# A change to a kernel

A Trainium2 kernel in raw Bass for eight cores. Each change is traced through the code before it is run; then its result is given, and at the end why.

## The inputs

From the reference program:

~~~python
kernel_name = 'mk_adaln_d1_jaxref_r4_85a4fd'
_drawn_inputs = setup_inputs
def setup_inputs(seed: int=0):
    np.random.seed(seed)
    _w = jnp.asarray
    def _L0_attn_setup():
        import jax, jax.numpy as jnp
        import numpy as np
        B, SQ, H = (2, 512, 512)
        NH = 16
        HN = H // NH
        key = jax.random.key(seed)
        ks = jax.random.split(key, 6)
        query = jax.random.normal(ks[0], (B, SQ, H), dtype=jnp.float32)
        k_in = jax.random.normal(ks[1], (B, SQ, H), dtype=jnp.float32)
        v_in = jax.random.normal(ks[2], (B, SQ, H), dtype=jnp.float32)
        Wqkv = jax.random.normal(ks[3], (3 * H, H), dtype=jnp.float32) * (1.0 / np.sqrt(H))
        Wproj = jax.random.normal(ks[4], (H, H), dtype=jnp.float32) * (1.0 / np.sqrt(H))
        bproj = jnp.zeros((H,), dtype=jnp.float32)
        return {'query': query, 'key': k_in, 'value': v_in, 'Wqkv': Wqkv, 'Wproj': Wproj, 'bproj': bproj}
    _L0_attn_in = _L0_attn_setup()
    def _L0_ffn_setup():
        import jax, jax.numpy as jnp
        import numpy as np
        DIM = 512
        HID = 1408
        ZERO_POINT = 128.0
        def _qlinear(x, wq, scale):
            W = (wq.astype(jnp.float32) - ZERO_POINT) * scale[:, None]
            return jnp.einsum('bsd,hd->bsh', x, W)
        key = jax.random.key(seed)
        ks = jax.random.split(key, 7)
        B, S = (4, 512)
        sg = jax.random.uniform(ks[1], (HID,)) * (0.02 / np.sqrt(DIM)) + 0.0001
        su = jax.random.uniform(ks[3], (HID,)) * (0.02 / np.sqrt(DIM)) + 0.0001
        sd = jax.random.uniform(ks[5], (DIM,)) * (0.02 / np.sqrt(HID)) + 0.0001
        return {'x': jax.random.normal(ks[0], (B, S, DIM), dtype=jnp.float32), 'wq_gate': jax.random.randint(ks[2], (HID, DIM), 0, 64, dtype=jnp.int32), 's_gate': sg, 'wq_up': jax.random.randint(ks[4], (HID, DIM), 0, 64, dtype=jnp.int32), 's_up': su, 'wq_down': jax.random.randint(ks[6], (DIM, HID), 0, 64, dtype=jnp.int32), 's_down': sd}
    _L0_ffn_in = _L0_ffn_setup()
    _L0_c = _w((lambda *s: np.random.randn(*s).astype(np.float32) * 0.05)(2, 512))
    _L0_wmod = _w((lambda *s: np.random.randn(*s).astype(np.float32) * 0.05)(512, 6 * 512) * 512 ** (-0.5))
    _d = {'L0_attn_query': _L0_attn_in['query'], 'L0_attn_key': _L0_attn_in['key'], 'L0_attn_value': _L0_attn_in['value'], 'L0_attn_Wqkv': _L0_attn_in['Wqkv'], 'L0_attn_Wproj': _L0_attn_in['Wproj'], 'L0_attn_bproj': _L0_attn_in['bproj'], 'L0_ffn_wq_gate': _L0_ffn_in['wq_gate'], 'L0_ffn_s_gate': _L0_ffn_in['s_gate'], 'L0_ffn_wq_up': _L0_ffn_in['wq_up'], 'L0_ffn_s_up': _L0_ffn_in['s_up'], 'L0_ffn_wq_down': _L0_ffn_in['wq_down'], 'L0_ffn_s_down': _L0_ffn_in['s_down'], 'L0_c': _L0_c, 'L0_wmod': _L0_wmod}
    _x0 = _d['L0_attn_query']
    _d['L0_attn_query'] = jax.random.normal(jax.random.fold_in(jax.random.key(seed), 1), (2, 1024, 512), dtype=_x0.dtype)
    del _x0
    return _d
def setup_inputs(seed=0):
    import zlib
    import numpy as np
    out = dict(_drawn_inputs(seed))
    spreads = {'L0_attn_bproj': (0.0, 0.334)}
    factors = {'L0_attn_Wqkv': 3.369,
     'L0_attn_Wproj': 3.366,
     'L0_ffn_s_gate': 8.0,
     'L0_ffn_s_up': 8.0,
     'L0_ffn_s_down': 8.0}
    for name, (base, spread) in spreads.items():
        noise = np.random.default_rng([zlib.crc32(name.encode()), seed]).standard_normal(out[name].shape)
        drawn = base * np.exp(spread * noise) if base else spread * noise
        out[name] = jnp.asarray(drawn.astype(out[name].dtype))
    for name, factor in factors.items():
        out[name] = (out[name] * factor).astype(out[name].dtype)
    return out
~~~

## The kernel

This version passes the check below. Parts that the changes do not touch are left out, as marked.

~~~python
import numpy as np
import concourse.bass as bass
import concourse.mybir as mybir
from concourse.bass_utils import run_bass_kernel_spmd
FP32 = mybir.dt.float32
FP32R = mybir.dt.float32r
INT32 = mybir.dt.int32
UINT32 = mybir.dt.uint32
ALU = mybir.AluOpType
ACT = mybir.ActivationFunctionType
AX = mybir.AxisListType
CORES = 8
P = 128
B, SEQ, D = 2, 1024, 512
NTOK = B * SEQ
NH, HD = 16, 32
QUARTERS = CORES // B
OWN = SEQ // QUARTERS
OT = OWN // P
KT = D // P
CH_HEADS = NH // B
HG = P // HD
NHG = CH_HEADS // HG
NG = B * NHG
KV = CH_HEADS * HD
HID = 1408
HT = HID // P
BANK = 512
CH = BANK
NCH = NTOK // CH
CT = CH // P
NKT = SEQ // P
NMOD = 6
CA, SA, GA, GB, CB, SB = range(NMOD)
MOD_COLUMNS = (1, 0, 2, 5, 4, 3)
EPS = 1e-5
# ... lines 37 to 40 left out
USES = [("P", 0, CA), ("S", 0, CA), ("P", 0, SA), ("S", 0, SA), ("K", 0, 0), ("K", 0, 1), ("Q", 0, 0), ("V", 0, 0), ("V", 0, 1),
# ... lines 42 to 47 left out
STACK = len(K_ROWS) * HD
ROUNDS = HG * OT * 2
UNITS = NG * NKT
PAIRS = UNITS // 2
PSLOTS = 4
# ... lines 53 to 58 left out
ROUND_ORDER = [(g, h, qt, half) for b in range(B) for half in range(2)
# ... lines 60 to 72 left out
WP_HI_AT = (1, 2, 3, 4)
# ... lines 74 to 76 left out
def build(nc, x, cT, wmod, wq, wk, wv, wproj, bproj, wg, sg, wu, su, wd, sd, out):
    base = (nc.sbuf_base + 31) // 32 * 32
    mark = [base]
    def place(name, shape, dtype, at=None):
# ... lines 81 to 86 left out
    ident, _ = place("ident", [P, P], FP32)
# ... lines 88 to 94 left out
    modcol, _ = place("modcol", [P, NMOD, KT, B], FP32)
    sg_col, _ = place("sg_col", [P, HT], FP32)
    su_col, _ = place("su_col", [P, HT], FP32)
    stats, _ = place("stats", [P, CT, 6], FP32)
    meanvar, _ = place("meanvar", [P, CT, 2], FP32)
    var_eps, _ = place("var_eps", [P, CT], FP32)
    rstd, _ = place("rstd", [P, CT], FP32)
    spare, _ = place("spare", [P, 1], FP32)
    minus_half, _ = place("minus_half", [P, CT], FP32)
# ... lines 104 to 106 left out
    wmax1, _ = place("wmax1", [P, 1], FP32)
    wmax_row, _ = place("wmax_row", [1, P], FP32)
# ... lines 109 to 112 left out
        t, at = place(f"k_stack{b}", [P, NHG, HG, SEQ], FP32R)
        k_stack.append(t), at_kst.append(at)
        t, at = place(f"q_stack{b}", [P, NHG, HG, OWN], FP32R)
# ... lines 116 to 134 left out
    wp_lo, _ = place("wp_lo", [P, NG, D], FP32R, at=early)
    wp_hi, _ = place("wp_hi", [P, NG, D], FP32R)
# ... lines 137 to 141 left out
    ctx, _ = place("ctx", [P, OWN], FP32)
    rden, _ = place("rden", [P, OWN], FP32)
    ctx_hi, _ = place("ctx_hi", [P, 2, OWN], FP32R)
    ctx_lo, _ = place("ctx_lo", [P, 2, OWN], FP32R)
# ... lines 146 to 153 left out
    x1, _ = place("x1", [P, OT, D], FP32, at=at_kst[0] + 4 * HT * D)
    assert HT * D + OT * D <= NHG * HG * SEQ
    hs, _ = place("hs", [P, 2, HT, OWN], FP32R, at=at_kst[1])
    xs, _ = place("xs", [P, 2, KT, OWN], FP32R, at=at_kst[1] + 8 * HT * OWN)
# ... lines 158 to 160 left out
    x2full, _ = place("x2full", [P, KT, OWN], FP32, at=at_v + 16 * OWN)
    xn2, _ = place("xn2", [P, OT, D], FP32, at=at_wmod)
    yy, _ = place("yy", [P, OT, D], FP32, at=at_wmod + 4 * OT * D)
    S = nc.alloc_psum_tensor("S", [P, HG, BANK], FP32)
    M = nc.alloc_psum_tensor("M", [P, 2, BANK], FP32)
    A = nc.alloc_psum_tensor("A", [P, 2, BANK], FP32)
    def sem(name):
        return nc.alloc_semaphore(name)
    c_loaded, small_loaded, own_loaded, wp_loaded, rows_loaded, stored = (sem(n) for n in (
        "c_loaded", "small_loaded", "own_loaded", "wp_loaded", "rows_loaded", "stored"))
    k_restacked = [sem(f"k_restacked{ch}") for ch in range(NCH)]
    q_restacked = [sem(f"q_restacked{b}") for b in range(B)]
    k_copied = [sem(f"k_copied{ch}") for ch in range(NCH)]
    q_copied = [sem(f"q_copied{b}") for b in range(B)]
    x_loaded = [sem(f"x_loaded{i}") for i in range(2)]
    w_loaded = [sem(f"w_loaded{i}") for i in range(3)]
    wmod_loaded = [sem(f"wmod_loaded{i}") for i in range(2)]
    ffn_loaded = [sem(f"ffn_loaded{j}") for j in range(3)]
    consts_ready, selectors_ready, pool_chain, dve_chain, cond_ready = (sem(n) for n in (
        "consts_ready", "selectors_ready", "pool_chain", "dve_chain", "cond_ready"))
    var_ready, rstd_ready, xn_ready, xT_ready = (sem(n) for n in ("var_ready", "rstd_ready", "xn_ready", "xT_ready"))
    hT_hi_ready, hT_full_ready, hT_lo_ready = (sem(n) for n in ("hT_hi_ready", "hT_full_ready", "hT_lo_ready"))
    w_hi_ready, w_lo_ready = ([sem(f"{n}{i}") for i in range(3)] for n in ("w_hi_ready", "w_lo_ready"))
    use_done, part_hi = sem("use_done"), sem("part_hi")
    bank_free = [sem(f"bank_free{i}") for i in range(2)]
    ones_ready, max_ready, max_done, nmax_ready, m_turned, mrow_ready = (sem(n) for n in (
        "ones_ready", "max_ready", "max_done", "nmax_ready", "m_turned", "mrow_ready"))
    scores_ready, exp_done, pair_done, pv_done, den_done = (sem(n) for n in (
# ... lines 189 to 194 stand in the diff
    wmax_reduced, wmax_spread, wide_ready = (sem(n) for n in ("wmax_reduced", "wmax_spread", "wide_ready"))
    x1_ready, var2_ready, rstd2_ready, xn2_ready, x2T_ready, x2_hi, x2_full, x2_lo, x2_hi_late, x2_full_late, x2_lo_late = (sem(n) for n in (
        "x1_ready", "var2_ready", "rstd2_ready", "xn2_ready", "x2T_ready", "x2_hi", "x2_full", "x2_lo", "x2_hi_late", "x2_full_late", "x2_lo_late"))
    gate_done, up_done, silu_done, gated_ready, h_hi, h_lo, h_lo_last, down_done, y_scaled = (sem(n) for n in (
        "gate_done", "up_done", "silu_done", "gated_ready", "h_hi", "h_lo", "h_lo_last", "down_done", "y_scaled"))
    y_ready = [sem(f"y_ready{tt}") for tt in range(OT)]
    def wait(eng, semaphore, value):
        if value > 0:
            eng.wait_ge(semaphore, value)
    KINDS = ("K", "Q", "V")
# ... lines 205 to 214 left out
    def restack_keys(eng, ch, rows, copied=k_restacked):
        wait_evacuated(eng, ("K", ch, NHG - 1))
        at = ch % (NCH // B) * CH
        for row in rows:
            for h in range(HG):
                to = k_stack[ch // (NCH // B)][HD * row:HD * (row + 1), :, h, at:at + CH]
                of = stage[HD * h:HD * (h + 1), :, K_ROWS[row], :]
                eng.dma_start(to.bitcast(FP32), of.bitcast(FP32)).then_inc(copied[ch], 16)
    def restack_queries(eng, b, rows, copied=q_restacked):
        wait_evacuated(eng, ("Q", b * (NCH // B), 0))
        for row in rows:
            for h in range(HG):
                to = q_stack[b][HD * row:HD * (row + 1), :, h, :]
                of = q_stage[HD * h:HD * (h + 1), Q_ROWS[row], :].rearrange("d (g t) -> d g t", g=NHG)
                eng.dma_start(to.bitcast(FP32), of.bitcast(FP32)).then_inc(copied[b], 16)
# ... lines 230 to 238 left out
        return sum(not direct(before) for before in range(j + 1))
# ... lines 240 to 250 left out
        eng.wait_ge(wide_ready, 1)
        is_wide = eng.value_load(wide[0:1, 0:1])
        with eng.If(is_wide == 0):
            program(weights)
        with eng.Else():
            program(wide_weights)
    def if_wide(eng, program):
        eng.wait_ge(wide_ready, 1)
        is_wide = eng.value_load(wide[0:1, 0:1])
        with eng.If(is_wide != 0):
# ... lines 261 to 271 stand in the diff
    def _(sp):
        def load_x(ch):
            wait(sp, xT_ready, (ch - 1) * KT)
            sp.dma_start(xin[:, ch % 2, :, :], x[ch]).then_inc(x_loaded[ch % 2], 16)
        def load_mod(n):
            wait(sp, use_done, USE_AT[next(use for use in USES if use[0] == "P" and use[2] == n - 2)] + 1 if n >= 2 else 0)
            sp.dma_start(wmod_sb[:, n % 2, :, :], wmod[n]).then_inc(wmod_loaded[n % 2], 16)
        def load_w(part):
            sp.dma_start(w_raw[:, part, :, :], (wk, wq, wv)[part]).then_inc(w_loaded[part], 16)
        sp.dma_start(cond_in[:, :, :], cT).then_inc(c_loaded, 16)
# ... lines 282 to 291 left out
        restack_keys(sp, 0, range(2))
        restack_queries(sp, 0, range(1))
        load_x(3)
        restack_keys(sp, 1, range(2))
        load_mod(CB)
        load_mod(SB)
        restack_keys(sp, 2, range(2))
        restack_queries(sp, 1, range(1))
        sp.wait_ge(xT_ready, 3 * KT)
        sp.dma_start(wp_raw[:, :, :], wproj).then_inc(wp_loaded, 16)
        restack_keys(sp, 3, range(2))
        sp.wait_ge(use_done, len(USES))
        sp.dma_start(ffn_raw[0][:, :], wg).then_inc(ffn_loaded[0], 16)
        sp.dma_start(ffn_raw[1][:, :], wu).then_inc(ffn_loaded[1], 16)
        sp.dma_start(bproj_bc[:, :], bproj.rearrange("(o n) -> o n", o=1).broadcast_to([P, D])).then_inc(rows_loaded, 16)
        sp.dma_start(sd_bc[:, :], sd.rearrange("(o n) -> o n", o=1).broadcast_to([P, D])).then_inc(rows_loaded, 16)
# ... lines 308 to 321 stand in the diff
        def mod_partial(n, bank):
            for kt in range(KT):
                rows = slice(HD * kt, HD * (kt + 1))
                mm = pe.matmul(bank[rows, :], cond[:, kt, :], wmod_sb[:, n % 2, kt, :], start=True, stop=True, tile_position=(0, HD * kt))
            return mm
        def mod_sum(n, bank):
            if n in (GA, GB):
                return pe.matmul(bank, own_row[:, :], partial[:, n % 2, :], start=True, stop=True)
            for jt in range(KT):
                mm = pe.matmul(bank[:, jt * B:(jt + 1) * B], partial[:, n % 2, jt * P:(jt + 1) * P], quarter[:, 0:B], start=True, stop=True)
            return mm
        def turn_x(ch, tiles):
            pe.wait_ge(xn_ready, ch + 1)
            for kt in tiles:
                wait(pe, hT_full_ready, (ch - 1) * KT + kt + 1)
                if ch > VECTOR_SPLIT:
                    pe.wait_ge(hT_hi_ready, (ch - 1) * KT + kt + 1)
                for i in range(CT):
                    mm = pe.transpose(S[:, kt, i * P:(i + 1) * P], xin[:, ch % 2, i, kt * P:(kt + 1) * P], ident[:, :])
                mm.then_inc(xT_ready, 1)
# ... lines 342 to 356 left out
        def keys_low(n, rounds):
            _, ch, i = USES[n]
            for kt in range(KT):
                pe.wait_ge(hT_lo_ready, ch * KT + kt + 1)
                mm = pe.matmul(A[:, n % 2, :], w_hi[:, 0, kt, i * P:(i + 1) * P], hT_lo[:, ch % 2, kt, :], start=False, stop=(kt == KT - 1))
# ... lines 362 to 364 left out
        def project(n):
            rounds = list(rounds_in(USES[n]))
            kind, ch, i = USES[n]
            bank, slot = A[:, n % 2, :], ch % 2
            wait(pe, bank_free[n % 2], n // 2)
            if kind == "P":
                pe.wait_ge(wmod_loaded[i % 2], 16 * (i // 2 + 1))
                mm = mod_partial(i, bank)
            elif kind == "S":
                wait_evacuated(pe, next(use for use in USES if use[0] == "P" and use[2] == i))
                mm = mod_sum(i, bank)
            else:
                part = KINDS.index(kind)
# ... lines 378 to 387 left out
                for tile in range(2):
                    for kt in range(KT):
# ... lines 390 to 398 left out
                        mm = three(target, left, right, kt, kt == 0, kt == KT - 1)
                        if tile == 1 and kt == KT - 1:
                            mm.then_inc(use_done, 1)
                        step = tile * KT + kt
# ... lines 403 to 408 left out
        def max_scores(n):
            g, h, qt, half = ROUND_ORDER[n]
# ... lines 411 to 421 left out
        def turn_m(g, rounds):
# ... lines 423 to 425 left out
            for r in range(HG * OT):
                h, qt = r // OT, r % OT
                mm = pe.transpose(M[0:1, r // 4, r % 4 * P:(r % 4 + 1) * P], nmax[:, g % 2, h, qt:qt + 1], ident[:, :])
            mm.then_inc(m_turned, 1)
        def scores(u):
# ... lines 431 to 436 left out
            for h in range(HG):
                mm = pe.matmul(S[:, u % 2 * 2 + h // 2, h % 2 * OWN:(h % 2 + 1) * OWN], k_stack[b][0:STACK + 1, hg, h, kt * P:(kt + 1) * P],
                               q_stack[b][0:STACK + 1, hg, h, :], start=True, stop=True)
            mm.then_inc(scores_ready, 1)
        def pv(u):
# ... lines 442 to 444 left out
            if kt == 0:
                wait(pe, ctx_lo_ready, (g - 1) * OT)
            for h in range(HG):
                at = (hg * HG + h) * HD
                mm = pe.matmul(A[HD * h:HD * (h + 1), g % 2, 0:OWN], v[:, b * NKT + kt, at:at + HD], probs[:, u % PSLOTS, h, :],
                               start=(kt == 0), stop=(kt == NKT - 1), tile_position=(0, HD * h), skip_group_check=True)
            mm.then_inc(pv_done, 1)
        def den(j, tiles=range(2)):
            g = 2 * j // NKT
            if direct(j):
                terms = [probs[:, (2 * j + t) % PSLOTS, :, :] for t in tiles]
# ... lines 456 to 458 left out
            last = 2 * j % NKT == NKT - 2 and tiles[-1] == 1
            for t, term in enumerate(terms):
                for h in range(HG):
                    mm = pe.matmul(A[HD * h:HD * (h + 1), g % 2, OWN:2 * OWN], ones[:, :], term[:, h, :],
                                   start=False, stop=(last and t == len(terms) - 1), tile_position=(0, HD * h), skip_group_check=True)
            if tiles[-1] == 1:
                mm.then_inc(den_done, 1)
        def proj(g):
            if g == 0:
                pe.wait_ge(wp_lo_ready, NG)
                pe.wait_ge(mrow_ready, NG)
            for tt in range(OT):
# ... lines 471 to 477 stand in the diff
        pe.wait_ge(consts_ready, 1)
        keep_clock(24, M[:, 0, 0:P])
        pe.wait_ge(cond_ready, 1)
        pe.wait_ge(selectors_ready, 2)
        pe.wait_ge(x_loaded[0], 16)
        keep_clock(14, M[:, 0, 0:P])
        for ch in range(NCH):
            uses = uses_of(ch)
            for i, use in enumerate(uses):
                project(USE_AT[use])
                if use == ("S", 0, CA):
# ... lines 489 to 491 left out
                if use == ("S", 0, SA):
                    keep_clock(4, M[:, 0, 0:P])
# ... lines 494 to 498 left out
        for u in range(UNITS):
# ... lines 500 to 516 left out
            if u >= 4 and u % 2 == 0:
                den((u - 4) // 2)
            for n in rounds[2:]:
                max_scores(n)
            if u in PROJ_AT:
                proj(PROJ_AT[u])
            if kt == TURN_AT and g + 1 < NG:
                turn_m(g + 1, rounds.start)
        pv(UNITS - 2)
        den(PAIRS - 1, range(1))
        den(PAIRS - 2)
# ... lines 528 to 547 stand in the diff
            if weights is ffn_w:
                pe.wait_ge(wide_conv_ready, 3)
            gate_w, up_w, down_w = weights
            gate_w, up_w = (w[:, :].rearrange("p (t n) -> p t n", t=KT) for w in (gate_w, up_w))
            down_w = down_w[:, :].rearrange("p (t n) -> p t n", t=HT)
            def gate_up(ht, w, bank):
                for h in range(2):
                    for kt in range(KT):
                        mm = pe.matmul(bank, w[:, kt, ht * P:(ht + 1) * P], typed(xs[:, h, kt, :]),
                                       start=(h + kt == 0), stop=(h * kt == KT - 1))
                return mm
            def down(ht, tt, parts=range(2)):
                for h in parts:
                    if ht < HT - 1:
                        pe.wait_ge((h_hi, h_lo)[h], ht + 1)
                    else:
                        pe.wait_ge((h_hi, h_lo_last)[h], (HT, 1)[h])
                    mm = pe.matmul(M[:, tt, :], typed(hs[:, h, ht, tt * P:(tt + 1) * P]), down_w[:, ht, :],
                                   start=(h + ht == 0), stop=(h * ht == HT - 1))
                return mm
            for h, order in enumerate((range(KT), LOW_ORDER)):
                for n, kt in enumerate(order):
                    if kt < KT // 2:
# ... lines 571 to 583 stand in the diff
                gate_up(ht, up_w, up_bank(ht)).then_inc(up_done, 1)
                if ht == 2:
                    pe.wait_ge(conv_ready, 3 * PIECES)
                    pe.wait_ge(x1_ready, 1)
                if ht >= 2:
                    for tt in range(OT):
                        down(ht - 2, tt)
            for tt in range(OT):
                down(HT - 2, tt)
            for tt in range(OT):
                down(HT - 1, tt, (0,))
            for tt in range(OT):
                down(HT - 1, tt, (1,)).then_inc(down_done, 1)
        pe.wait_ge(conv_ready, 2 * PIECES)
        pe.wait_ge(ctx_ready, NG * OT)
# ... lines 599 to 601 left out
    def _(act):
# ... lines 603 to 605 left out
        def high_w(part):
            act.wait_ge(w_loaded[part], 16)
            nc.scalar.activation(w_hi[:, part, :, :], w_raw[:, part, :, :], ACT.Copy).then_inc(w_hi_ready[part], 1)
        def split_x(ch, tiles):
            if ch == 0:
                for n in (CA, SA):
                    wait_evacuated(act, ("S", 0, n))
            wait(act, use_done, USE_AT[("V", ch - 2, 1)] + 1 if ch >= 2 else 0)
            for kt in tiles:
# ... lines 615 to 617 left out
                nc.scalar.activation(hT_full[:, ch % 2, kt, :], S[:, kt, :], ACT.Identity, bias=modcol[:, SA, kt, b:b + 1],
                                     scale=modcol[:, CA, kt, b:b + 1]).then_inc(hT_full_ready, 1)
                if ch < VECTOR_SPLIT:
                    continue
                nc.scalar.activation(hT_hi[:, ch % 2, kt, :], S[:, kt, :], ACT.Identity, bias=modcol[:, SA, kt, b:b + 1],
                                     scale=modcol[:, CA, kt, b:b + 1]).then_inc(hT_hi_ready, 1)
        def evacuate(n):
            kind, ch, i = USES[n]
            bank = A[:, n % 2, :]
# ... lines 627 to 629 left out
            if kind == "P":
                wait(act, use_done, next((USE_AT[u] + 1 for u in USES if u[0] == "S" and u[2] == i - 2), 0))
                wait(act, gates_ready, 1 if i in (CB, SB) else 0)
                nc.scalar.activation(partial[:, i % 2, :], bank, ACT.Copy).then_inc(bank_free[n % 2], 1)
            elif kind in "KQ":
# ... lines 635 to 639 left out
                nc.scalar.activation(staging(USES[n])[:, 0, :], bank, ACT.Copy, scale=NORM if kind == "Q" else 1.0).then_inc(part_hi, 1)
            elif kind == "V":
                at = ch * CT + 2 * i
                nc.scalar.activation(v[:, at:at + 2, :], bank.rearrange("p (t n) -> p t n", t=2), ACT.Copy).then_inc(bank_free[n % 2], 1)
            else:
                nc.scalar.activation(gate_raw[:, i - GA, :], bank, ACT.Copy).then_inc(bank_free[n % 2], 1)
        def copy_m(g):
            act.wait_ge(m_turned, g + 1)
            nc.scalar.activation(q_stack[g // NHG][STACK:STACK + 1, g % NHG, :, :].rearrange("p h t -> p (h t)"),
                                 M[0:1, :, :].rearrange("p h t -> p (h t)"), ACT.Copy).then_inc(mrow_ready, 1)
# ... lines 650 to 656 stand in the diff
            evacuate(USE_AT[use])
        high_w(0)
        split_x(0, range(KT))
        high_w(1)
        high_w(2)
        for ch in range(NCH):
            for use in uses_of(ch)[4 if ch == 0 else 0:]:
                evacuate(USE_AT[use])
                if ch + 1 < NCH:
                    if use == TURN_X[ch]:
# ... lines 667 to 678 left out
        for u in range(UNITS):
            g, kt = u // NKT, u % NKT
            act.wait_ge(scores_ready, u + 1)
            wait(act, pv_done, u - PSLOTS + 1)
# ... lines 683 to 686 left out
                else:
                    act.wait_ge(pair_done, sums_to(j))
            nc.scalar.activation(probs[:, u % PSLOTS, :, :].rearrange("p h t -> p (h t)"),
                                 S[:, u % 2 * 2:u % 2 * 2 + 2, :].rearrange("p h t -> p (h t)"), ACT.Exp).then_inc(exp_done, 1)
            if u in WP_HI_AT:
                part = WP_HI_AT.index(u)
                act.wait_ge(wp_gated, 1)
                nc.scalar.activation(wp_hi[:, part, :], wp_raw[:, part, :], ACT.Copy).then_inc(wp_hi_ready, 1)
            if kt == TURN_AT and g + 1 < NG:
                copy_m(g + 1)
# ... lines 697 to 710 stand in the diff
            if ht < HT:
                act.wait_ge(gate_done, ht + 1)
                wait(act, gated_ready, ht - 1)
                nc.scalar.activation(gsil[:, ht % 2, :], gate_bank(ht), ACT.Silu, scale=sg_col[:, ht:ht + 1]).then_inc(silu_done, 1)
# ... lines 715 to 720 stand in the diff
        def link(instruction):
            links[0] += 1
            instruction.then_inc(dve_chain, 1)
            dve.wait_ge(dve_chain, links[0])
        def stats_x(ch, tiles=range(CT)):
            dve.wait_ge(x_loaded[ch % 2], 16 * (ch // 2 + 1))
            wait(dve, rstd_ready, ch)
            for i in tiles:
                last = nc.vector.bn_stats(stats[:, i, :], xin[:, ch % 2, i, :])
            if tiles[-1] < CT - 1:
                return
            link(last)
            for i in range(CT):
                last = nc.vector.bn_aggr(meanvar[:, i, :], stats[:, i, :])
            last.then_inc(var_ready, 1)
        def norm_x(ch):
            dve.wait_ge(rstd_ready, ch + 1)
            for i in range(CT):
                last = nc.vector.tensor_scalar(xin[:, ch % 2, i, :], xin[:, ch % 2, i, :], meanvar[:, i, 0:1], rstd[:, i:i + 1],
                                               ALU.subtract, ALU.mult)
# ... lines 741 to 744 left out
        def evacuate(n):
            kind, ch, i = USES[n]
            bank = A[:, n % 2, :]
            if kind == "S" and i not in (GA, GB):
                dve.wait_ge(use_done, n + 1)
                copy_columns(i, bank).then_inc(bank_free[n % 2], 1)
            if kind in "KQ":
                to = staging(USES[n])
                dve.wait_ge(part_hi, STAGED.index(USES[n]) + 1)
                nc.vector.scalar_tensor_tensor(to[:, 1, :], bank, NORM if kind == "Q" else 1.0, to[:, 0, :].bitcast(FP32),
                                               ALU.mult, ALU.subtract).then_inc(bank_free[n % 2], 1)
        def take_max(n):
            g, h, qt, half = ROUND_ORDER[n]
            dve.wait_ge(max_ready, n + 1)
            nc.vector.tensor_reduce(half_max[:, g, h, qt, half:half + 1], M[:, n % 2, :], AX.X, ALU.max).then_inc(max_done, 1)
            if n == LAST_ROUND[g]:
                dve.wait_ge(max_done, n + 1)
                wait(dve, m_turned, g - 1)
                nc.vector.tensor_reduce(nmax[:, g % 2, :, :], half_max[:, g, :, :, :], AX.X, ALU.max, negate=True).then_inc(nmax_ready, 1)
        def low_w():
            dve.wait_ge(w_hi_ready[0], 1)
            nc.vector.tensor_tensor(w_lo[:, 0, :, :], w_raw[:, 0, :, :], w_hi[:, 0, :, :].bitcast(FP32), ALU.subtract).then_inc(w_lo_ready[0], 1)
        def split_x(ch):
# ... lines 768 to 772 left out
            for kt in range(KT):
                dve.wait_ge(hT_hi_ready, ch * KT + kt + 1)
                nc.vector.tensor_tensor(hT_lo[:, ch % 2, kt, :], hT_full[:, ch % 2, kt, :], hT_hi[:, ch % 2, kt, :].bitcast(FP32),
                                        ALU.subtract).then_inc(hT_lo_ready, 1)
                if kt + 2 < KT:
                    high(kt + 2)
        def invert(g, half):
            at = slice(half * P, (half + 1) * P)
            dve.wait_ge(den_done, (g + 1) * NKT // 2)
            nc.vector.reciprocal(rden[:, at], A[:, g % 2, OWN + at.start:OWN + at.stop]).then_inc(rden_ready, 1)
        def scale_ctx(g, half):
# ... lines 784 to 795 stand in the diff
            for n in (GA, GB):
                wait_evacuated(dve, ("S", 2, n))
            link(nc.vector.scalar_tensor_tensor(gate_rows, gate_in, -1.0, gate_in, ALU.mult, ALU.max))
        def sign_gates():
            nc.vector.tensor_scalar(gate_rows, gate_rows, GATE_FLOOR, 2.0, ALU.max, ALU.mult)
            nc.vector.tensor_scalar(gate_in, gate_in, 0.0, -0.5, ALU.is_ge, ALU.add).then_inc(gates_sized, 1)
        def scale_rows():
            dve.wait_ge(rows_loaded, 32)
            dve.wait_ge(gates_ready, 1)
            nc.vector.tensor_tensor(sd_bc[:, :], sd_bc[:, :], gates[:, 1, :], ALU.mult)
            nc.vector.tensor_tensor(bproj_bc[:, :], bproj_bc[:, :], gates[:, 0, :], ALU.mult).then_inc(rows_scaled, 1)
        def convert_weights(j, piece):
            at = slice(piece * HT * D // PIECES, (piece + 1) * HT * D // PIECES)
            dve.wait_ge(ffn_loaded[j], 16)
            nc.vector.tensor_scalar(ffn_w_r[j][:, at], ffn_raw[j][:, at].bitcast(UINT32), -ZERO_POINT, None, ALU.add, ALU.max,
                                    accum_out=wmax[:, j, piece:piece + 1]).then_inc(conv_ready, 1)
        def largest_weights():
            dve.wait_ge(conv_ready, 3 * PIECES)
            nc.vector.tensor_reduce(wmax1[:, :], wmax[:, :, :], AX.XY, ALU.max).then_inc(wmax_reduced, 1)
        def find_width():
            dve.wait_ge(wmax_spread, 16)
            link(nc.vector.tensor_reduce(wmax_all[:, :], wmax_row[:, :], AX.X, ALU.max))
            nc.vector.tensor_scalar(wide[:, :], wmax_all[:, :], EXACT_R, None, ALU.is_gt).then_inc(wide_ready, 1)
        def restore_weights():
            for j in range(3):
                dve.wait_ge(ffn_loaded[j], 32)
                nc.vector.tensor_scalar(ffn_w[j][:, :], ffn_raw[j][:, :], -ZERO_POINT, None, ALU.add).then_inc(wide_conv_ready, 1)
# ... lines 823 to 832 left out
        for ch in range(NCH):
            for use in uses_of(ch)[4 if ch == 0 else 0:]:
# ... lines 835 to 845 left out
                if use == ("S", 2, GB):
# ... lines 847 to 849 left out
        for u in range(UNITS):
            g, kt = u // NKT, u % NKT
            for n in rounds_of(u):
                take_max(n)
            if kt in (3, 4) and g >= 1:
                invert(g - 1, kt - 3)
                scale_ctx(g - 1, kt - 3)
            if kt == 6 and g >= 1:
                for half in range(OT):
                    low_ctx(g - 1, half)
            if u == 2 * NKT + 2:
                scale_rows()
# ... lines 862 to 890 stand in the diff
        for ht in range(HT):
            dve.wait_ge(up_done, ht + 1)
            dve.wait_ge(silu_done, ht + 1)
            wait(dve, h_lo, ht - 1)
            nc.vector.scalar_tensor_tensor(gated[:, ht % 2, :], up_bank(ht), su_col[:, ht:ht + 1], gsil[:, ht % 2, :],
                                           ALU.mult, ALU.mult).then_inc(gated_ready, 1)
        dve.wait_ge(h_hi, HT)
        nc.vector.tensor_tensor(hs[:, 1, HT - 1, :], gated[:, (HT - 1) % 2, :], hs[:, 0, HT - 1, :].bitcast(FP32), ALU.subtract).then_inc(h_lo_last, 1)
        dve.wait_ge(x1_ready, 1)
        for tt in range(OT):
# ... lines 901 to 908 stand in the diff
        def link(instruction):
            links[0] += 1
            instruction.then_inc(pool_chain, 1)
            pool.wait_ge(pool_chain, links[0])
        nc.gpsimd.memset(minus_half[:, :], -0.5)
        nc.gpsimd.memset(ones[:, :], 1.0)
        nc.gpsimd.memset(cond[:, :, :], 0.0)
        link(nc.gpsimd.memset(ident[:, :], 0.0))
        nc.gpsimd.affine_select(out=ident[:, :], in_=ident[:, :], compare_op=ALU.not_equal, fill=1.0, base=0,
                                pattern=[[-1, P]], channel_multiplier=1).then_inc(consts_ready, 1)
        def root(tiles, ready):
            link(nc.gpsimd.tensor_scalar(var_eps[:, tiles], meanvar[:, tiles, 1], EPS, None, ALU.add))
            nc.gpsimd.tensor_tensor(rstd[:, tiles], var_eps[:, tiles], minus_half[:, tiles], ALU.pow).then_inc(ready, 1)
        def low_x(ch):
            for kt in range(KT):
# ... lines 924 to 926 left out
                nc.gpsimd.tensor_tensor(hT_lo[:, ch % 2, kt, :], hT_full[:, ch % 2, kt, :], hT_hi[:, ch % 2, kt, :].bitcast(FP32),
                                        ALU.subtract).then_inc(hT_lo_ready, 1)
# ... lines 929 to 934 left out
        for ch in range(NCH):
            pool.wait_ge(var_ready, ch + 1)
            root(slice(0, CT), rstd_ready)
            if ch == 0:
                for part in (1, 2):
                    pool.wait_ge(w_hi_ready[part], 1)
                    nc.gpsimd.tensor_tensor(w_lo[:, part, :, :], w_raw[:, part, :, :], w_hi[:, part, :, :].bitcast(FP32),
                                            ALU.subtract).then_inc(w_lo_ready[part], 1)
# ... lines 943 to 949 left out
        nc.gpsimd.tensor_tensor(gates[:, :, :], gates[:, :, :], gate_raw[:, :, :], ALU.mult).then_inc(gates_ready, 1)
# ... lines 951 to 953 left out
        nc.gpsimd.tensor_tensor(wp_raw[:, :, :], wp_raw[:, :, :], gates[:, 0:1, :].broadcast_to([P, NG, D]), ALU.mult).then_inc(wp_gated, 1)
        pool.wait_ge(wp_gated, 1)
        for g in range(NHG, NG):
            ones_row(g)
        wait_keys(pool, NCH - 1)
        for j in range(PAIRS):
            if not direct(j):
                pool.wait_ge(exp_done, 2 * j + 2)
                wait(pool, den_done, j - 1)
                nc.gpsimd.tensor_tensor(psum2[:, j % 2, :, :], probs[:, 2 * j % PSLOTS, :, :], probs[:, (2 * j + 1) % PSLOTS, :, :],
                                        ALU.add).then_inc(pair_done, 1)
            for part in range(NG):
                if WP_LO_AT[part] == j:
                    pool.wait_ge(wp_hi_ready, part + 1)
                    nc.gpsimd.tensor_tensor(wp_lo[:, part, :], wp_raw[:, part, :], wp_hi[:, part, :].bitcast(FP32), ALU.subtract).then_inc(wp_lo_ready, 1)
            if j == 11:
                pool.wait_ge(own_loaded, 16)
# ... lines 971 to 982 stand in the diff
            nc.gpsimd.tensor_tensor(xs[:, 1, kt, :], x2full[:, kt, :], xs[:, 0, kt, :].bitcast(FP32), ALU.subtract).then_inc(x2_lo, 1)
        for ht in range(HT - 1):
            pool.wait_ge(h_hi, ht + 1)
            nc.gpsimd.tensor_tensor(hs[:, 1, ht, :], gated[:, ht % 2, :], hs[:, 0, ht, :].bitcast(FP32), ALU.subtract).then_inc(h_lo, 1)
        pool.wait_ge(x1_ready, 1)
        pool.wait_ge(y_scaled, 1)
        nc.gpsimd.tensor_tensor(yy[:, 0, :], yy[:, 0, :], x1[:, 0, :], ALU.add).then_inc(y_ready[0], 1)
    block.__exit__(None, None, None)
def split_inputs(a):
    def columns(w, tiles):
        return np.ascontiguousarray(w.reshape(tiles, P, -1).transpose(1, 0, 2))
    x, c = a["L0_attn_query"], a["L0_c"]
    w_heads = a["L0_attn_Wqkv"].reshape(NH, 3, HD, D)
    shared = {
        "wmod": np.ascontiguousarray(np.stack([columns(a["L0_wmod"][:, m * D:(m + 1) * D], KT) for m in MOD_COLUMNS])),
        "bproj": np.ascontiguousarray(a["L0_attn_bproj"]),
        "wg": columns(a["L0_ffn_wq_gate"].T, KT).reshape(P, HT * D),
        "wu": columns(a["L0_ffn_wq_up"].T, KT).reshape(P, HT * D),
        "wd": columns(a["L0_ffn_wq_down"].T, HT).reshape(P, HT * D),
        "sg": np.ascontiguousarray(a["L0_ffn_s_gate"].reshape(HT, P).T),
        "su": np.ascontiguousarray(a["L0_ffn_s_up"].reshape(HT, P).T),
# ... lines 1004 to 1006 left out
    for core in range(CORES):
# ... lines 1008 to 1010 left out
        tokens = np.concatenate([np.concatenate([x[b, own], x[b, :own.start], x[b, own.stop:]]) for b in batches])
# ... lines 1012 to 1014 left out
        for name, part in (("wq", 0), ("wk", 1), ("wv", 2)):
# ... lines 1016 to 1032 left out
    for core in range(CORES):
# ... lines 1034 to 1036 left out
~~~

## The check

Each version is built for the chip and then run in the instruction-level simulator with its race detector on. The run must end, and the outputs must be finite and agree with the reference within bounds. A version can fail by a data race, a semaphore race, a deadlock, NaN or inf, wrong values, a read of memory that it has not written, or a refusal by the build. The simulator fills memory that was never written with NaN and refuses most reads of bytes that still belong to an earlier tile. The race detector takes semaphore waits and drains, with what follows from them, as order. Queue order serves between TensorE's matmuls and transposes, except in the row-tile case below; on another engine it does not order a compute instruction's write after an earlier compute instruction's read, whatever the distance. It also counts as data races, when nothing orders them, two engines on one PSUM bank and 32-partition quadrant, reads included; two matmuls from different row tiles of one tiling mode into one bank and quadrant; and two Pool instructions in which different Q7 cores both read or both write the same 16 partitions, the cores being counted from each operand's start partition. A wait on an engine's compute instruction covers its earlier compute instructions. Most reads of SBUF or PSUM bytes last written under another tensor's name are refused, padding included.

## Change 1, to the kernel above

~~~diff
--- before.py
+++ after.py
@@ -189,6 +189,7 @@
         "scores_ready", "exp_done", "pair_done", "pv_done", "den_done"))
     rden_ready, ctx_ready, ctx_hi_ready, ctx_lo_ready = (sem(n) for n in (
         "rden_ready", "ctx_ready", "ctx_hi_ready", "ctx_lo_ready"))
+    last_lo_ready, x1_in_psum = sem("last_lo_ready"), sem("x1_in_psum")
     wp_gated, wp_hi_ready, wp_lo_ready, proj_ready, gates_sized, gates_ready, residual_ready = (sem(n) for n in (
         "wp_gated", "wp_hi_ready", "wp_lo_ready", "proj_ready", "gates_sized", "gates_ready", "residual_ready"))
     conv_ready, wide_conv_ready, rows_scaled = sem("conv_ready"), sem("wide_conv_ready"), sem("rows_scaled")
@@ -261,11 +262,13 @@
             program()
     columns_done, columns_ready = sem("columns_done"), sem("columns_ready")
     def ctx_home(g):
-        return A[:, g % 2, 0:OWN] if g < NG - 1 else ctx[:, :]
+        return A[:, g % 2, 0:OWN]
+    def turned_x2(kt):
+        return S[:, kt // 2, kt % 2 * OWN:(kt % 2 + 1) * OWN]
     def gate_bank(ht):
-        return A[:, 0, 0:OWN] if ht == 0 else S[:, ht % 2, 0:OWN]
+        return A[:, 0, 0:OWN] if ht == 0 else S[:, ht % 2 * 2, 0:OWN]
     def up_bank(ht):
-        return A[:, 1, 0:OWN] if ht == 0 else S[:, 2 + ht % 2, 0:OWN]
+        return A[:, 1, 0:OWN] if ht == 0 else S[:, ht % 2 * 2 + 1, 0:OWN]
     block = nc.Block()
     block.__enter__()
     @block.sync
@@ -308,14 +311,16 @@
         sp.wait_ge(scores_ready, NHG * NKT)
         sp.dma_start(ffn_raw[2][:, :], wd).then_inc(ffn_loaded[2], 16)
         sp.dma_start(x1[:, :, :], x[0][:, 0:OT, :]).then_inc(own_loaded, 16)
+        sp.wait_ge(wmax_reduced, 1)
+        with nc.allow_non_contiguous_dma("a single column"):
+            sp.dma_start(wmax_row[:, :], wmax1[:, :]).then_inc(wmax_spread, 16)
         def reload_weights():
             sp.wait_ge(conv_ready, 3 * PIECES)
             for j, w in enumerate((wg, wu, wd)):
                 sp.dma_start(ffn_raw[j][:, :], w).then_inc(ffn_loaded[j], 16)
         if_wide(sp, reload_weights)
-        for tt in range(OT):
-            sp.wait_ge(y_ready[tt], 1)
-            sp.dma_start(out[tt * P:(tt + 1) * P, :], yy[:, tt, :]).then_inc(stored, 16)
+        sp.wait_ge(y_ready[0], 1)
+        sp.dma_start(out[0:P, :], yy[:, 0, :]).then_inc(stored, 16)
         sp.wait_ge(stored, 16 * OT)
     @block.tensor
     def _(pe):
@@ -471,7 +476,20 @@
                 pe.wait_ge(ctx_lo_ready, g * OT + tt + 1)
                 tokens = slice(tt * P, (tt + 1) * P)
                 three(M[:, tt, :], [c[:, g % 2, tokens] for c in (ctx_hi, ctx_lo)], [w[:, g, :] for w in (wp_hi, wp_lo)],
-                      g, g == 0, g == NG - 1).then_inc(proj_ready, 1)
+                      g, g == 0, False).then_inc(proj_ready, 1)
+        def add_residual(tt):
+            pe.wait_ge(residual_ready, tt + 1)
+            pe.matmul(M[:, tt, :], ident[:, :], x1[:, tt, :], start=False, stop=False)
+        def last_proj(tt):
+            g, tokens = NG - 1, slice(tt * P, (tt + 1) * P)
+            pe.wait_ge(ctx_hi_ready, g * OT + tt + 1)
+            for w in (wp_hi, wp_lo):
+                pe.matmul(M[:, tt, :], ctx_hi[:, g % 2, tokens], w[:, g, :], start=False, stop=False)
+            if tt == 0:
+                pe.wait_ge(last_lo_ready, 1)
+            else:
+                pe.wait_ge(ctx_lo_ready, g * OT + 1)
+            pe.matmul(M[:, tt, :], ctx_lo[:, g % 2, tokens], wp_hi[:, g, :], start=False, stop=True).then_inc(proj_ready, 1)
         def keep_clock(steps, bank):
             for _ in range(steps):
                 pe.matmul(bank, ident[:, :], ident[:, :], start=True, stop=True)
@@ -528,20 +546,21 @@
         pv(UNITS - 1)
         den(PAIRS - 1, range(1, 2))
         proj(NG - 2)
-        pe.wait_ge(residual_ready, OT)
-        for tt in range(OT):
-            pe.matmul(M[:, tt, :], ident[:, :], x1[:, tt, :], start=False, stop=False)
-        proj(NG - 1)
+        add_residual(0)
+        last_proj(0)
+        add_residual(1)
+        last_proj(1)
         pe.wait_ge(ctx_lo_ready, (NG - 1) * OT)
         pe.wait_ge(exp_done, UNITS)
         for at, n in enumerate((CB, SB)):
             mod_sum(n, A[:, 0, at * KT * B:(at + 1) * KT * B]).then_inc(columns_done, 1)
         keep_clock(CLOCK_STEPS, S[:, 0, 0:P])
-        for tt in range(OT):
-            pe.wait_ge(xn2_ready, tt + 1)
-            for kt in range(KT):
-                mm = pe.transpose(S[:, kt, tt * P:(tt + 1) * P], xn2[:, tt, kt * P:(kt + 1) * P], ident[:, :])
-                mm.then_inc(x2T_ready, 1)
+        for tt, tiles in ((0, range(KT)), (1, range(KT // 2)), (1, range(KT // 2, KT))):
+            pe.wait_ge(xn2_ready, tt + tiles[-1] // 2 if tt else 1)
+            for kt in tiles:
+                mm = pe.transpose(turned_x2(kt)[:, tt * P:(tt + 1) * P], xn2[:, tt, kt * P:(kt + 1) * P], ident[:, :])
+                if tt == 1:
+                    mm.then_inc(x2T_ready, 1)
         def ffn(weights):
             def typed(a):
                 return a if weights is ffn_w_r else a.bitcast(FP32)
@@ -571,13 +590,14 @@
                         pe.wait_ge((x2_hi, x2_lo)[h], kt + 1)
                     else:
                         pe.wait_ge((x2_hi_late, x2_lo_late)[h], kt + 1 - KT // 2)
-                    for w, bank, done in ((gate_w, gate_bank(0), gate_done), (up_w, up_bank(0), up_done)):
-                        mm = pe.matmul(bank, w[:, kt, 0:P], typed(xs[:, h, kt, :]), start=(h + n == 0), stop=(h * n == KT - 1))
-                        if h * n == KT - 1:
-                            mm.then_inc(done, 1)
+                    for ht in range(2):
+                        for w, bank, done in ((gate_w, gate_bank(ht), gate_done), (up_w, up_bank(ht), up_done)):
+                            mm = pe.matmul(bank, w[:, kt, ht * P:(ht + 1) * P], typed(xs[:, h, kt, :]), start=(h + n == 0), stop=(h * n == KT - 1))
+                            if h * n == KT - 1:
+                                mm.then_inc(done, 1)
             pe.wait_ge(x2_full, KT // 2)
             pe.wait_ge(x2_full_late, KT // 2)
-            for ht in range(1, HT):
+            for ht in range(2, HT):
                 wait(pe, silu_done, ht - 1)
                 gate_up(ht, gate_w, gate_bank(ht)).then_inc(gate_done, 1)
                 wait(pe, gated_ready, ht - 1)
@@ -650,7 +670,7 @@
         def high_ctx(g):
             for half in range(OT):
                 at = slice(half * P, (half + 1) * P)
-                act.wait_ge(ctx_ready, g * OT + half + 1 if g == NG - 1 else (g + 1) * OT)
+                act.wait_ge(ctx_ready, (g + 1) * OT)
                 wait(act, proj_ready, (g - 1) * OT)
                 nc.scalar.activation(ctx_hi[:, g % 2, at], ctx_home(g)[:, at], ACT.Copy).then_inc(ctx_hi_ready, 1)
         for use in uses_of(0)[:4]:
@@ -697,14 +717,13 @@
             if kt == 5 and g >= 1:
                 high_ctx(g - 1)
         nc.scalar.activation(spare[:, :], ones[:, 0:1], ACT.Silu)
-        high_ctx(NG - 1)
         act.wait_ge(columns_ready, 2)
         for part, ready in ((xs[:, 0, :, :], x2_hi), (x2full, x2_full)):
             for kt in range(KT // 2):
-                act.wait_ge(x2T_ready, KT + kt + 1)
-                nc.scalar.activation(part[:, kt, :], S[:, kt, 0:OWN], ACT.Identity,
+                act.wait_ge(x2T_ready, KT // 2)
+                nc.scalar.activation(part[:, kt, :], turned_x2(kt), ACT.Identity,
                                      bias=modcol[:, SB, kt, 0:1], scale=modcol[:, CB, kt, 0:1]).then_inc(ready, 1)
-        act.wait_ge(xn2_ready, OT)
+        act.wait_ge(xn2_ready, OT + 1)
         nc.scalar.activation(x1[:, :, :], M[:, :, :], ACT.Copy).then_inc(x1_ready, 1)
         act.wait_ge(small_loaded, 32)
         for ht in range(HT + 1):
@@ -715,6 +734,11 @@
             if ht >= 1:
                 act.wait_ge(gated_ready, ht)
                 nc.scalar.activation(hs[:, 0, ht - 1, :], gated[:, (ht - 1) % 2, :], ACT.Copy).then_inc(h_hi, 1)
+            if ht == 3:
+                act.wait_ge(x1_ready, 1)
+                nc.scalar.activation(A[:, 1, :], x1[:, 1, :], ACT.Copy).then_inc(x1_in_psum, 1)
+        act.wait_ge(y_ready[1], 1)
+        act.dma_start(out[P:2 * P, :], yy[:, 1, :]).then_inc(stored, 16)
     @block.vector
     def _(dve):
         links = [0]
@@ -784,12 +808,17 @@
             at = slice(half * P, (half + 1) * P)
             dve.wait_ge(pv_done, (g + 1) * NKT)
             dve.wait_ge(rden_ready, g * OT + half + 1)
-            wait(dve, ctx_hi_ready, g * OT)
-            wait(dve, ctx_lo_ready, g * OT)
             nc.vector.tensor_tensor(ctx_home(g)[:, at], A[:, g % 2, at], rden[:, at], ALU.mult).then_inc(ctx_ready, 1)
+        def last_ctx(half):
+            g, at = NG - 1, slice(half * P, (half + 1) * P)
+            dve.wait_ge(pv_done, UNITS)
+            dve.wait_ge(rden_ready, g * OT + half + 1)
+            dve.wait_ge(proj_ready, (g - 1) * OT)
+            for to, ready in ((ctx_hi[:, g % 2, at], ctx_hi_ready), (ctx[:, at], ctx_ready)):
+                nc.vector.tensor_tensor(to, A[:, g % 2, at], rden[:, at], ALU.mult).then_inc(ready, 1)
         def low_ctx(g, half):
             at = slice(half * P, (half + 1) * P)
-            dve.wait_ge(ctx_hi_ready, g * OT + half + 1 if g == NG - 1 else (g + 1) * OT)
+            dve.wait_ge(ctx_hi_ready, (g + 1) * OT)
             nc.vector.tensor_tensor(ctx_lo[:, g % 2, at], ctx_home(g)[:, at], ctx_hi[:, g % 2, at].bitcast(FP32), ALU.subtract).then_inc(ctx_lo_ready, 1)
         gate_rows, gate_in = (t[:, :, :].rearrange("p g n -> p (g n)") for t in (gates, gate_raw))
         def size_gates():
@@ -862,29 +891,34 @@
             for n in pieces_of(u):
                 convert_weights(n // PIECES, n % PIECES)
         largest_weights()
-        for step, half in ((invert, 0), (scale_ctx, 0), (invert, 1), (low_ctx, 0), (scale_ctx, 1), (low_ctx, 1)):
-            step(NG - 1, half)
         find_width()
+        for half in range(OT):
+            invert(NG - 1, half)
+            last_ctx(half)
+        dve.wait_ge(ctx_ready, NG * OT)
+        nc.vector.tensor_tensor(ctx_lo[:, (NG - 1) % 2, P:OWN], ctx[:, P:OWN], ctx_hi[:, (NG - 1) % 2, P:OWN].bitcast(FP32),
+                                ALU.subtract).then_inc(ctx_lo_ready, 1)
         for tt in range(OT):
             dve.wait_ge(proj_ready, (NG - 1) * OT + tt + 1)
             link(nc.vector.bn_stats(stats[:, tt, :], M[:, tt, :]))
-            nc.vector.bn_aggr(meanvar[:, tt, :], stats[:, tt, :]).then_inc(var2_ready, 1)
-        for tt in range(OT):
+            link(nc.vector.bn_aggr(meanvar[:, tt, :], stats[:, tt, :]))
+            nc.vector.tensor_scalar(var_eps[:, tt:tt + 1], meanvar[:, tt, 1:2], EPS, None, ALU.add).then_inc(var2_ready, 1)
+        for tt, columns in ((0, slice(0, D)), (1, slice(0, D // 2)), (1, slice(D // 2, D))):
             dve.wait_ge(rstd2_ready, tt + 1)
-            nc.vector.tensor_scalar(xn2[:, tt, :], M[:, tt, :], meanvar[:, tt, 0:1], rstd[:, tt:tt + 1],
+            nc.vector.tensor_scalar(xn2[:, tt, columns], M[:, tt, columns], meanvar[:, tt, 0:1], rstd[:, tt:tt + 1],
                                     ALU.subtract, ALU.mult).then_inc(xn2_ready, 1)
         dve.wait_ge(columns_done, 2)
         for at, n in enumerate((CB, SB)):
             copy_columns(n, A[:, 0, at * KT * B:(at + 1) * KT * B]).then_inc(columns_ready, 1)
         dve.wait_ge(columns_ready, 2)
-        for n, kt in enumerate(range(KT // 2, KT)):
-            dve.wait_ge(x2T_ready, KT + kt + 1)
-            nc.vector.tensor_scalar(x2full[:, kt, :], S[:, kt, 0:OWN], modcol[:, CB, kt, 0:1],
-                                    modcol[:, SB, kt, 0:1], ALU.mult, ALU.add).then_inc(x2_full_late, 1)
-            dve.wait_ge(x2_full_late, n + 1)
-            nc.vector.tensor_copy(xs[:, 0, kt, :], x2full[:, kt, :]).then_inc(x2_hi_late, 1)
+        dve.wait_ge(x2T_ready, KT)
+        for part, ready in ((xs[:, 0, :, :], x2_hi_late), (x2full, x2_full_late)):
+            for kt in range(KT // 2, KT):
+                nc.vector.tensor_scalar(part[:, kt, :], turned_x2(kt), modcol[:, CB, kt, 0:1],
+                                        modcol[:, SB, kt, 0:1], ALU.mult, ALU.add).then_inc(ready, 1)
         for n, kt in enumerate(range(KT // 2, KT)):
             dve.wait_ge(x2_hi_late, n + 1)
+            dve.wait_ge(x2_full_late, n + 1)
             nc.vector.tensor_tensor(xs[:, 1, kt, :], x2full[:, kt, :], xs[:, 0, kt, :].bitcast(FP32), ALU.subtract).then_inc(x2_lo_late, 1)
         if_wide(dve, restore_weights)
         dve.wait_ge(small_loaded, 32)
@@ -901,8 +935,8 @@
             dve.wait_ge(down_done, tt + 1)
             nc.vector.tensor_tensor(yy[:, tt, :], M[:, tt, :], sd_bc[:, :], ALU.mult).then_inc(y_scaled, 1)
         dve.wait_ge(y_scaled, OT)
-        for tt in range(1, OT):
-            nc.vector.tensor_tensor(yy[:, tt, :], yy[:, tt, :], x1[:, tt, :], ALU.add).then_inc(y_ready[tt], 1)
+        dve.wait_ge(x1_in_psum, 1)
+        nc.vector.tensor_tensor(yy[:, 1, :], yy[:, 1, :], A[:, 1, :], ALU.add).then_inc(y_ready[1], 1)
     @block.gpsimd
     def _(pool):
         links = [0]
@@ -971,12 +1005,13 @@
                 pool.wait_ge(rows_scaled, 1)
                 for tt in range(OT):
                     nc.gpsimd.tensor_tensor(x1[:, tt, :], x1[:, tt, :], bproj_bc[:, :], ALU.add).then_inc(residual_ready, 1)
-        pool.wait_ge(wmax_reduced, 1)
-        with nc.allow_non_contiguous_dma("a single column"):
-            pool.dma_start(wmax_row[:, :], wmax1[:, :]).then_inc(wmax_spread, 16)
+        pool.wait_ge(ctx_ready, (NG - 1) * OT + 1)
+        pool.wait_ge(ctx_hi_ready, (NG - 1) * OT + 1)
+        nc.gpsimd.tensor_tensor(ctx_lo[:, (NG - 1) % 2, 0:P], ctx[:, 0:P], ctx_hi[:, (NG - 1) % 2, 0:P].bitcast(FP32),
+                                ALU.subtract).then_inc(last_lo_ready, 1)
         for tt in range(OT):
             pool.wait_ge(var2_ready, tt + 1)
-            root(slice(tt, tt + 1), rstd2_ready)
+            nc.gpsimd.tensor_tensor(rstd[:, tt:tt + 1], var_eps[:, tt:tt + 1], minus_half[:, tt:tt + 1], ALU.pow).then_inc(rstd2_ready, 1)
         for kt in range(KT // 2):
             pool.wait_ge(x2_hi, kt + 1)
             pool.wait_ge(x2_full, kt + 1)
~~~

### Trace

1. The hunks in diff order.
 - New semaphores `last_lo_ready` and `x1_in_psum`.
 - `ctx_home(g)` is always `A[:, g % 2, 0:OWN]`. `turned_x2(kt)` packs two kt tiles per S bank. `gate_bank`/`up_bank` for ht ≥ 1 become S banks 0/1 (even ht) and 2/3 (odd ht).
 - SP issues the `wmax_row` DMA and only the first output store.
 - PE: `proj` never stops its group; `add_residual` and `last_proj` are added; the x2 transposes run in three groups with new `xn2_ready` waits; the first FFN loop covers ht 0 and 1.
 - ACT: `high_ctx(NG-1)` goes; x2 reads `turned_x2`, waits on `xn2_ready` OT+1; x1[1] is copied to A bank 1 at ht 3; ACT stores output half 1.
 - DVE: `last_ctx`; two waits leave `scale_ctx`; `var_eps` moves here; xn2 is written in three pieces; the late x2 half is computed twice; the last add reads A bank 1.
 - Pool: low half 0 of the last ctx, `pow` alone, no wmax DMA.

2. Constants: D=512, KT=4, OWN=256, OT=2, NHG=2, NG=4, UNITS=32, HT=11.

3. Last context group, g=3, slot 1. `last_ctx` waits `pv_done` 32, the matching `rden_ready`, and `proj_ready` 4. Could ctx_hi or ctx_lo slot 1 still be in use by `proj(1)`? `proj_ready` reaches 4 only after both tiles of g=1, so the slot is free. `ctx_hi_ready` changes producer from ACT to DVE: ACT gives 1 to 6, and DVE passed `ctx_hi_ready` 6 in `low_ctx(2, ...)` before adding 7 and 8. No two increments can be confused.

4. Low halves. Pool waits `ctx_ready` 7 and `ctx_hi_ready` 7, then writes `ctx_lo[:, 1, 0:P]` and raises `last_lo_ready` to 1. DVE waits `ctx_ready` 8, which covers its earlier ctx_hi write on the same engine, writes columns P:OWN and raises `ctx_lo_ready` from 6 to 7. PE's `last_proj(0)` waits `last_lo_ready` 1 and `last_proj(1)` waits `ctx_lo_ready` 3·2+1 = 7. The counts agree.

5. The `scale_ctx` waits that went were `ctx_hi_ready` g·OT and `ctx_lo_ready` g·OT. For g ≤ 2 the target is now and was already A; `ctx` is written only by `last_ctx`, once per half. Nothing is left unguarded by their removal in printed lines.

6. M banks. `proj(2)`, `add_residual(0)`, `last_proj(0)` write M0 and give `proj_ready` 7; PE then writes M1 while DVE reads M0 for `bn_stats`: separate banks. The flags: `start` only at g=0, `stop` on the last product of `last_proj`. `residual_ready` is awaited as tt+1, and x1[tt] is ready by then.

7. Variance. DVE links stats to aggr, aggr to the `var_eps` add, which raises `var2_ready` tt+1. Pool then does `pow` and raises `rstd2_ready`. The DVE normalisation waits `rstd2_ready` tt+1. This closes.

8. The three xn2 pieces. DVE loops `((0, slice(0, D)), (1, slice(0, D // 2)), (1, slice(D // 2, D)))`, each with `.then_inc(xn2_ready, 1)`. So value 1 means tile 0 is complete, value 2 means tile 1 columns 0:256, value 3 means tile 1 columns 256:512.

9. The PE waits: `pe.wait_ge(xn2_ready, tt + tiles[-1] // 2 if tt else 1)`. The conditional covers the whole sum.
 - (0, range(4)): value 1. Reads xn2[:, 0, :]. Correct.
 - (1, range(2)): tiles[-1] = 1, 1 // 2 = 0, value 1 + 0 = 1. Reads xn2[:, 1, 0:256], whose write is increment 2.
 - (1, range(2, 4)): tiles[-1] = 3, 3 // 2 = 1, value 2. Reads xn2[:, 1, 256:512], whose write is increment 3.
Both tile 1 waits are one short.

10. Does something else order those writes before the transposes? PE's preceding waits are `ctx_lo_ready` 6, `exp_done` 32 and xn2 value 1. The DVE write of piece 2 comes after the instruction giving value 1, so value 1 does not cover it. The transposes wait on nothing later from DVE: `columns_done` goes from PE to DVE, and `columns_ready` is not awaited by PE here. So PE reads of xn2[:, 1, ...] are unordered with the DVE writes on every schedule.

11. Would the run read stale bytes first, since xn2 lies at `at_wmod`? After value 1, PE still has four fp32 128-column transposes of tile 0, while DVE writes 256 columns in roughly 0.4 µs, given `rstd2_ready` 2 by then. Tile 1's statistics precede piece 1 on DVE, and Pool's `pow` of one column can overlap piece 1. Thus the data are probably there in simulated time, and what remains is missing order. A stale read under another name is possible but less likely.

12. S banks in x2. Groups 2 and 3 fill bank 0, then bank 1. ACT waits `x2T_ready` 2 and reads bank 0; DVE waits 4 and reads bank 1. PE's transposes write only bank 1 while ACT reads bank 0. The tile 0 transposes of all banks precede in order on PE.

13. FFN start. ht 0 uses A0 and A1, ht 1 uses S2 and S3; A0's modulation columns are read before `columns_ready` 2, which precedes `x2_hi`. ht=2 writes S0/S1 after `x2_full` 2 and `x2_full_late` 2, covering their readers. ht=3 waits `silu_done` 2 and `gated_ready` 2, freeing S2/S3.

14. A bank 1 at ACT ht=3: ACT has passed `gated_ready` 3, so DVE's read of `up_bank(0)` is over, and PE is done with A. DVE reads it after `x1_in_psum` 1. `stored` gets 16 from SP and 16 from ACT, total 32 = 16·OT. x1 is written by ACT after `xn2_ready` 3, the correct count.

15. Weighing: the certain fault is the xn2 wait being one short, with no other ordering edge; the race detector should report the PE read of xn2[:, 1, ...] against the DVE write. Second, and less likely, is a stale read at the same place. The forecast is a data race.

Verdict before the run: it fails with a data race (chance of passing: 4 in 100).

### Result

The version failed with a data race.

~~~text
RaceCondition: Single-core race (core 0)
READ(xn2_111) without proper synchronization with prior op WRITE(xn2_111) which is DVE instruction #212, but this READ is only synchronized with DVE instructions through #211.
Prior Instruction I-2869 : DVE TensorScalarPtr out=[dt.float32@xn2_111_set+512:[[1024, 128], [1, 256]]] in=[dt.float32@M_set+512:[[1024, 128], [1, 256]], dt.float32@meanvar_55_set+2:[[8, 128], [1, 1]], dt.float32@rstd_57_set+1:[[4, 128], [1, 1]]] op0=AluOpType.subtract reverse0=False op1=AluOpType.mult reverse1=False apply_transpose=False is_tensor_scalar_addr=False is_scalar_tensor_tensor=False is_tensor_tensor_scan=False negate_second_output=False  update:S[xn2_ready]++1
Current Instruction I-1489 :  PE Matmult out=[dt.float32@S_set+128:[[2048, 128], [1, 128]]] in=[dt.float32@ident_43_set:[[128, 128], [1, 128]], dt.float32@xn2_111_set+512:[[1024, 128], [1, 128]]] start_tensor_calc=True stop_tensor_calc=True is_transpose=True tile_size=(128, 128) tile_position=(0, 0)  update:S[x2T_ready]++1
~~~

## Trying a fix

Steps 8 to 10 found it. The write is DVE #212, `xn2` offset 512 with 256 columns, the second `xn2_ready` increment. PE reads it as kt 0 of tile 1 after value 1, hence "only synchronized" through #211. Both tile 1 waits need one more, 2 and 3.

~~~diff
--- before.py
+++ after.py
@@ -557,5 +557,5 @@
         keep_clock(CLOCK_STEPS, S[:, 0, 0:P])
         for tt, tiles in ((0, range(KT)), (1, range(KT // 2)), (1, range(KT // 2, KT))):
-            pe.wait_ge(xn2_ready, tt + tiles[-1] // 2 if tt else 1)
+            pe.wait_ge(xn2_ready, tt + 1 + tiles[-1] // 2 if tt else 1)
             for kt in tiles:
                 mm = pe.transpose(turned_x2(kt)[:, tt * P:(tt + 1) * P], xn2[:, tt, kt * P:(kt + 1) * P], ident[:, :])
~~~

The three waits become 1, 2 and 3, each equal to the increment of the piece that the transposes read. DVE adds all three without waiting on these transposes, so no cycle arises. The ACT wait `OT + 1` is already 3. The remaining risk is a fault that the first one hid, in the new FFN bank order, the last context halves or the output stores; their printed waits recount correctly, but left-out lines remain. Chance of passing: 85 in 100.

The patched version passed the check.

The run confirms that the waits 1, 2 and 3 suffice in the checker; the patched version was not run on a chip. The patch cures the fault with no more order than the data need: each transpose group still waits only for its own piece, so the split of tile 1 is kept and nothing is given up. The ACT wait `OT + 1` already counts all three pieces, and the printed code shows no further wait to mend.

## Why change 1 failed

A read on another engine must be ordered after the write by a wait that covers it, directly or through a chain of waits. The check's description gives this rule, and the message reports that such order is missing here. Before the change DVE wrote each tile of `xn2` whole with one increment, and PE's `pe.wait_ge(xn2_ready, tt + 1)` counted exactly that.

A chip has the same missing order. The Trainium skill's page "Trainium Architecture — The Big Picture" states that engines synchronise only through semaphores and that unsynchronised access to the same memory is a real hazard. PE may then read bytes that DVE has not yet written.

The trace in hindsight. The forecast was right, by the true cause. Steps 8 to 10 decided it, and they hold.

Step 11 rested on a guess: when it was made, "the data are probably there in simulated time" had no run behind it. The message settles that the order is missing.

The pass of the patched version shows, for the checker, no further fault in the parts that steps 3 to 7 and 12 to 14 traced: `ctx_lo`, the S banks, A bank 1 and `stored`.

To carry over. When a write is split into more pieces that each raise one semaphore, tabulate the value after each piece and evaluate the reader's wait formula for every group, integer division included.
